# A change to a kernel

A Trainium2 kernel in raw Bass. Each change is traced through the code before it is run; then its result is given, and at the end why.

## The inputs

From the reference program:

~~~python
kernel_name = 'mk_adaln_ffn_d2_seqx_r4_25aa64'
~~~

The reference program's inputs, by name, type and shape:

~~~text
x: float32 [32, 64, 1024]
itok_B_0_15: int32 [32]
L0_cond_weight: float32 [16, 1024, 1024]
L0_ffn_W_base: float32 [1024, 1024]
L0_ffn_b_base: float32 [1024]
L0_ffn_W_router: float32 [8, 1024]
L0_ffn_lora_A: float32 [8, 16, 1024]
L0_ffn_lora_B: float32 [8, 1024, 16]
L1_cond_weights: float32 [16, 64, 64]
L1_ffn_up: float32 [16, 64, 256]
L1_ffn_down: float32 [16, 256, 64]
L1_ffn_perm: int32 [1024]
~~~

## The kernel

This version passes the check below. Parts that the changes do not touch are left out, as marked.

~~~python
from contextlib import ExitStack
import concourse.bass as bass
from concourse import mybir
F32 = mybir.dt.float32
F32R = mybir.dt.float32r
I32 = mybir.dt.int32
ALU = mybir.AluOpType
ACT = mybir.ActivationFunctionType
AX_X = mybir.AxisListType.X
P = 128
SEQS, TOK, D = 32, 64, 1024
IDS = 16
EXPERTS, RANK = 8, 16
HEADS, HD, HIDDEN = 16, 64, 256
ER = EXPERTS * RANK
AR = ER + EXPERTS
KT = D // P
SQ = 32
PAIRS = SEQS // 2
GSEQ = 8
GP = GSEQ // 2
GROUPS = SEQS // GSEQ
GT = GSEQ * TOK
STEPS = KT
LAST = GROUPS * STEPS
XBUF = 4
HALF = D // 2
BIG = -3.0e38
SEQ_BITS = 5
CS = KT // 2
SPLIT_ORDER = (0, 1, 4, 2, 3, 5, 6, 7)
C_SLOT = 13
GATHERS = range(PAIRS // 4, PAIRS // 4 + KT)
def build(nc, xT, x_seq, ids, adapters, w_base, b_base, lora_a_router, lora_b, mix, up, down, perm, out):
    ctx = ExitStack()
    with ctx:
        def sem(name):
            return ctx.enter_context(nc.semaphore(name))
        start = (nc.sbuf_base + P - 1) // P * P
        used = [0]
        def region(kib):
            used[0] += int(kib * 1024)
            return start + used[0] - int(kib * 1024)
        def at(offset, name, shape, dt=F32):
            return nc.alloc_sbuf_tensor_at(name, shape, dt, offset=offset)
        weights_at = region(64)
# ... lines 47 to 50 left out
        c_lo = at(c_at, "c_lo", [P, KT, SEQS * TOK], F32R)
        split_at = region(32)
        base_rows = at(split_at, "base_rows", [P, KT, KT, P])
        c_hi = at(split_at, "c_hi", [P, KT, GT], F32R)
        b_hi = at(split_at + 4 * 4096, "b_hi", [P, KT, P], F32R)
        hw_hi = at(split_at + 5 * 4096, "hw_hi", [P, 2 * GT], F32R)
        out_sb = at(split_at + 6 * 4096, "out_sb", [P, GT])
        c_hi_slots = at(split_at, "c_hi_slots", [P, (C_SLOT + 2) * GT], F32R)
        act_last = at(weights_at, "act_last", [P, 4, GT])
        x1_last = at(weights_at + 8192, "x1_last", [P, GT])
        y_hi_last = at(weights_at + 10240, "y_hi_last", [P, GT], F32R)
        y_lo_last = at(weights_at + 12288, "y_lo_last", [P, GT], F32R)
        x_in_at = region(8)
        x_in = at(x_in_at, "x_in", [P, 2, 2, KT, TOK])
        up_raw = at(x_in_at, "up_raw", [P, HIDDEN])
        up_hi = at(x_in_at + 2048, "up_hi", [P, HIDDEN], F32R)
        up_lo = at(x_in_at + 4096, "up_lo", [P, HIDDEN], F32R)
        down_sb = at(x_in_at + 6144, "down_sb", [P, 2, 2, 2, HD])
        c_tok_at = region(8)
# ... lines 70 to 79 left out
        placed = at(c_tok_at + 2816, "placed", [SEQS, 4 * SEQS])
        ones = at(c_tok_at + 1152, "ones", [SEQS, P])
        counts = at(c_tok_at + 2048, "counts", [1, 2, 2, PAIRS])
        lists = at(c_tok_at + 3328, "lists", [1, 4 * SEQS], I32)
        sooner = at(c_tok_at + 384, "sooner", [1, SEQS])
        equal = at(c_tok_at + 1024, "equal", [1, SEQS])
        cut = at(c_tok_at + 1792, "cut", [1, 2], I32)
        c_pair = at(c_tok_at + 4096, "c_pair", [P, KT, P])
        act_sb = at(c_tok_at, "act_sb", [P, 4, GT])
        ar_at = region(4.25)
        ar_sb = at(ar_at, "ar_sb", [P, KT, AR])
        y_hi = at(ar_at, "y_hi", [P, GT], F32R)
        y_lo = at(ar_at + 2048, "y_lo", [P, GT], F32R)
        hw_at, b_at = region(8), region(4)
        hw_t = at(hw_at, "hw_t", [P, SEQS * TOK])
        hw_lo = at(hw_at, "hw_lo", [P, SEQS * TOK], F32R)
        b_rows = at(b_at, "b_rows", [P, KT, ER])
        b_lo = at(b_at, "b_lo", [P, KT, P], F32R)
        xres = at(region(8), "xres", [P, XBUF, GT])
        x1_tok = at(region(2), "x1_tok", [P, GT])
        mix_at = region(4)
        mix_sb = at(mix_at, "mix_sb", [P, 2, GP, HD])
# ... lines 102 to 109 left out
        row_out = at(region(0.03125), "row_out", [P, KT], I32)
# ... lines 111 to 117 left out
        wide = [ctx.enter_context(nc.psum_tensor(f"wide{i}", [P, 2, GT], F32)) for i in range(2)]
        bank4 = ctx.enter_context(nc.psum_tensor("bank4", [P, GT], F32))
        y_wide = ctx.enter_context(nc.psum_tensor("y_wide", [P, 2, GT], F32))
        bank7 = ctx.enter_context(nc.psum_tensor("bank7", [P, GT], F32))
# ... lines 122 to 131 left out
        half_ps = banks[3]
        ids_in, sort_ids_in, perm_in, ar_in, b_in, bias_in, mix_in, up_in = (
            sem(n) for n in ("ids_in", "sort_ids_in", "perm_in", "ar_in", "b_in", "bias_in", "mix_in", "up_in"))
        base_in = [sem(f"base_in{j}") for j in range(KT)]
        x_in_in = [sem(f"x_in_in{i}") for i in range(2)]
        slot_in = [[sem(f"slot_in{z}_{k}") for k in range(KT)] for z in range(2)]
        xres_in = [sem(f"xres_in{i}") for i in range(XBUF)]
        stored = sem("stored")
        down_in = [sem(f"down_in{i}") for i in range(2)]
        waited = sem("waited")
        mix_ready, mix_begun, down_begun, half_kept = (
            sem(n) for n in ("mix_ready", "mix_begun", "down_begun", "half_kept"))
        ident_ok, consts, number_ok, sorting, placed_ok, sorted_done, order_ok = (
            sem(n) for n in ("ident_ok", "consts", "number_ok", "sorting", "placed_ok", "sorted_done", "order_ok"))
        loads_ok = sem("loads_ok")
        rows_ok, row_in_step, row_out_step = (sem(n) for n in ("rows_ok", "row_in_step", "row_out_step"))
        b_tr, b_hi_ok, b_ok, base_tr, base_turned, base_hi_ok, base_ok = (
            sem(n) for n in ("b_tr", "b_hi_ok", "b_ok", "base_tr", "base_turned", "base_hi_ok", "base_ok"))
        block_done, c_tok_ok, turn_done, c_pair_ok, c_kept, last_kept = (
            sem(n) for n in ("block_done", "c_tok_ok", "turn_done", "c_pair_ok", "c_kept", "last_kept"))
        router_done, gap_ok, tanh_ok, chain, hw_ok, hw_tr_done, hw_t_ok = (
            sem(n) for n in ("router_done", "gap_ok", "tanh_ok", "chain", "hw_ok", "hw_tr_done", "hw_t_ok"))
        part_used, c_hi_ok, c_lo_ok, hw_hi_ok, hw_lo_ok, up_hi_ok, up_ok = (
            sem(n) for n in ("part_used", "c_hi_ok", "c_lo_ok", "hw_hi_ok", "hw_lo_ok", "up_hi_ok", "up_ok"))
        c_done, x1_ok, tr_done, x1_tok_ok, y_done, y_hi_ok, y_ok = (
            sem(n) for n in ("c_done", "x1_ok", "tr_done", "x1_tok_ok", "y_done", "y_hi_ok", "y_ok"))
        u_done, act_ok, d_done, fin_ok = (sem(n) for n in ("u_done", "act_ok", "d_done", "fin_ok"))
# ... lines 159 to 161 left out
        def over_steps(eng, step, first=2):
            for j in range(first):
                step(0, j)
            with eng.Fori(0, GROUPS - 1) as g:
                for j in range(first, STEPS + first):
                    step(g + j // STEPS, j % STEPS)
            for j in range(first, STEPS):
                step(GROUPS - 1, j)
        def last_seqs(eng):
            return [eng.value_load(order[0:1, 2, (z + 1) * PAIRS - 1:(z + 1) * PAIRS], min_val=0, max_val=SEQS - 1)
                    for z in range(2)]
        def c_bank(g, j):
            return second_ps if early(g, j, 2) and j == 1 else c_ps
        def early(g, j, n):
            return isinstance(g, int) and g * STEPS + j < n
        def halved(g, j):
            return not late(g, j, XBUF)
        def late(g, j, n):
            return isinstance(g, int) and g * STEPS + j >= LAST - n
        def act_of(g, j):
            return act_last if late(g, j, 3) and j % 2 == 1 else act_sb
        def d_bank(g, j):
            return last_d_ps if late(g, j, 1) else d_ps
        def y_split(g, j):
            return (y_hi_last, y_lo_last) if late(g, j, 1) else (y_hi, y_lo)
        def c_hi_of(g, part):
            if part == 0:
                return c_hi_slots[:, bass.ds((g % 2) * (C_SLOT * GT), 2 * GT)].rearrange("p (k t) -> p k t", t=GT)
            return c_hi[:, part * KT // CS:(part + 1) * KT // CS, :]
        def c_hi_row(g, k):
            if k < KT // CS:
                return c_hi_slots[:, bass.ds((g % 2) * (C_SLOT * GT) + k * GT, GT)]
            return c_hi[:, k, :]
        def hw_slot(g):
            return bass.ds((g % 2) * GT, GT)
        block = ctx.enter_context(nc.Block(no_gpsimd_drain=True))
        @block.sync
        def _(sp):
            sp.dma_start(perm_sb[:, :], perm).then_inc(perm_in, 16)
            sp.dma_start(my_id[:, :], ids.rearrange("(s a) -> s a", a=1)).then_inc(sort_ids_in, 16)
            sp.dma_start(ids_sb[:, :], ids.rearrange("(a s) -> a s", a=1)).then_inc(ids_in, 16)
            sp.wait_ge(order_ok, 1)
            def of_order(row, t, z, most):
                return sp.value_load(order[0:1, row, bass.ds(t + z * PAIRS, 1)], min_val=0, max_val=most)
            def load_pair(t):
                which = [of_order(1, t, z, IDS - 1) for z in range(2)]
                changed = None if isinstance(t, int) and t == 0 else [of_order(3, t, z, 1) for z in range(2)]
                def rows(z, k):
                    sp.dma_start(ring[:, k, z, :], adapters[bass.ds(which[z], 1), k * P:(k + 1) * P, :]
                                 .rearrange("a p o -> p (a o)")).then_inc(slot_in[z][k], 16)
                def rows_of(lists):
                    for k in range(KT):
                        if changed is not None:
                            sp.wait_ge(block_done, (t - 1) * KT + k + 1)
                        for z in lists:
                            rows(z, k)
                if changed is None:
                    rows_of((0,))
                    return
                if isinstance(t, int) and t == 1:
                    with sp.If(changed[0]):
                        for k in range(KT):
                            rows(1, k)
                            sp.wait_ge(block_done, k + 1)
                            rows(0, k)
                    with sp.Else():
                        for k in range(KT):
                            rows(1, k)
                    return
                with sp.If(changed[0]):
                    with sp.If(changed[1]):
                        rows_of((0, 1))
                    with sp.Else():
                        rows_of((0,))
                with sp.Else():
                    with sp.If(changed[1]):
                        rows_of((1,))
            load_pair(0)
            load_pair(1)
            with sp.Fori(1, PAIRS // 2) as i:
                load_pair(i * 2)
                load_pair(i * 2 + 1)
            def load_up(j):
                for head in range(2):
                    sp.dma_start(up_raw[head * HD:(head + 1) * HD, :],
                                 up[:, (2 * j + head) * HIDDEN:(2 * j + head + 1) * HIDDEN]).then_inc(up_in, 16)
            def load_down(j):
                sp.dma_start(down_sb[:, j % 2, :, :, :], down[:, 2 * j:2 * j + 2, :, :]).then_inc(down_in[j % 2], 16)
            def load_mix(g, p):
                which = [sp.value_load(ids_sb[0:1, bass.ds(g * GSEQ + 2 * p + z, 1)], min_val=0, max_val=IDS - 1)
                         for z in range(2)]
                for z in range(2):
                    sp.dma_start(mix_sb[z * TOK:(z + 1) * TOK, bass.ds(g % 2, 1), p, :],
                                 mix[bass.ds(which[z], 1), :, :].rearrange("a c d -> c a d")).then_inc(mix_in, 16)
            sp.wait_ge(ids_in, 16)
            for p in range(GP):
                load_mix(0, p)
            sp.wait_ge(block_done, PAIRS * KT)
            load_up(0)
            load_down(0)
            load_down(1)
            def step(g, j):
                g1, j1 = g + (j + 1) // STEPS, (j + 1) % STEPS
                sp.wait_ge(up_ok, g * STEPS + j + 1)
                load_up(j1)
                if 2 <= j < 2 + GP and not (isinstance(g, int) and g == GROUPS - 1):
                    if j == 2:
                        sp.wait_ge(mix_ready, g + 1)
                    load_mix(g + 1, j - 2)
                sp.wait_ge(d_done, g * STEPS + j)
                load_down(j1)
            sp.wait_ge(up_ok, 1)
            load_up(1)
            with sp.Fori(0, GROUPS - 1) as g:
                for j in range(1, STEPS + 1):
                    step(g + j // STEPS, j % STEPS)
# ... lines 278 to 280 left out
        def _(pool):
            def on_its_own():
                pool.sem_inc(waited, 1)
            def gather(dst, table, rows, signal):
                pool.indirect_dma_start(dst, None, table, bass.IndirectOffsetOnAxis(ap=rows, axis=0)) \
                    .then_inc(signal, 16)
            def next_row(rows, stepped, j, n):
                pool.tensor_scalar(rows[:, j:j + 1], rows[:, j:j + 1], 1, None, ALU.add).then_inc(stepped, 1)
                pool.wait_ge(stepped, n + 1)
                on_its_own()
# ... lines 291 to 309 left out
            def keep_pair(t):
                seqs = [pool.value_load(order[0:1, 2, bass.ds(t + z * PAIRS, 1)], min_val=0, max_val=SEQS - 1)
                        for z in range(2)]
                pool.wait_ge(c_pair_ok, t * 2 + 2)
                on_its_own()
                for z in range(2):
                    pool.tensor_copy(c_all[:, :, bass.ds(seqs[z] * TOK, TOK)], c_pair[:, :, z * TOK:(z + 1) * TOK]) \
                        .then_inc(c_kept, 1)
# ... lines 318 to 324 left out
            pool.wait_ge(rows_ok, 2)
            for s in range(XBUF):
                next_row(row_in, row_in_step, s, s)
                gather(xres[:, s, :], x_rows, row_in[:, s:s + 1], xres_in[s])
            def store(g, j, src):
                pool.indirect_dma_start(out_rows, bass.IndirectOffsetOnAxis(ap=row_out[:, j:j + 1], axis=0),
                                        src, None).then_inc(stored, 16)
            def finish(g, j):
                b, nj = j % XBUF, (j + XBUF) % STEPS
                next_row(row_out, row_out_step, j, g * STEPS + j)
                refills = not late(g, j, XBUF)
                if refills:
                    next_row(row_in, row_in_step, nj, g * STEPS + j + XBUF)
                pool.wait_ge(fin_ok, g * STEPS + j + 1)
                on_its_own()
                if refills:
                    gather(xres[:, b, :], x_rows, row_in[:, nj:nj + 1], xres_in[b])
                store(g, j, out_sb[:, :] if refills else xres[:, b, :])
            with pool.Fori(0, GROUPS - 1) as g:
                for j in range(STEPS):
                    finish(g, j)
            for j in range(STEPS):
                finish(GROUPS - 1, j)
            pool.wait_ge(stored, LAST * 16)
        @block.tensor
        def _(pe):
            def transposes(dst, srcs, signal):
                for i, src in enumerate(srcs):
                    last = pe.transpose(dst[i // 4][:, (i % 4) * P:(i % 4 + 1) * P], src, ident[:, :])
                last.then_inc(signal, 1)
            def landings(t):
                return [pe.value_load(order[0:1, 4, bass.ds(t + z * PAIRS, 1)], min_val=16, max_val=16 * PAIRS)
                        for z in range(2)]
            def adapter_blocks(i, half, ks, landed):
                for k in ks:
                    if k == 0:
                        pe.wait_ge(x_in_in[half], i * 32 + 32)
                    for z in range(2):
                        pe.wait_ge(slot_in[z][k], landed[z])
                    for h in range(2):
                        for z in range(2):
                            last = pe.matmul(acc[half][h][z * TOK:(z + 1) * TOK, :], x_in[:, half, z, k, :],
                                             ring[:, k, z, h * HALF:(h + 1) * HALF],
                                             start=(k == 0), stop=(k == KT - 1), skip_group_check=True)
                    last.then_inc(block_done, 1)
            def twin_blocks(ks):
                for k in ks:
                    if k == 0:
                        pe.wait_ge(x_in_in[0], 32)
                    pe.wait_ge(slot_in[0][k], 16)
                    for h in range(2):
                        for z in range(2):
                            last = pe.matmul(acc[0][h][z * TOK:(z + 1) * TOK, :], x_in[:, 0, z, k, :],
                                             ring[:, k, 0, h * HALF:(h + 1) * HALF],
                                             start=(k == 0), stop=(k == KT - 1), skip_group_check=True)
                    last.then_inc(block_done, 1)
            def turn(t):
                pe.wait_ge(c_tok_ok, 2)
                transposes(turn_ps, [c_tok[:, k * P:(k + 1) * P] for k in range(KT)], turn_done)
            def router(t):
                pe.wait_ge(c_pair_ok, t * 2 + 2)
                for k in range(KT):
                    for z in range(2):
                        toks = slice(z * TOK, (z + 1) * TOK)
                        last = pe.matmul(router_ps[toks, 0:AR], c_pair[:, k, toks], ar_sb[:, k, :],
                                         start=(k == 0), stop=(k == KT - 1), skip_group_check=True)
                last.then_inc(router_done, 1)
            def turn_hw(t):
                pe.wait_ge(hw_ok, t + 1)
                for z in range(2):
                    half = slice(z * ER // 2, (z + 1) * ER // 2)
                    last = pe.matmul(hw_ps[half, 0:P], hw[:, half], ident[:, :], start=True, stop=True,
                                     skip_group_check=True)
                last.then_inc(hw_tr_done, 1)
            def turn_base(j):
                pe.wait_ge(base_in[j], 16)
                if j >= 2:
                    pe.wait_ge(base_turned, j - 1)
                transposes(base_ps[j % 2], [base_rows[:, j, k, :] for k in range(KT)], base_tr)
            def pair(i, half):
                t = i * 2 + half
                landed = landings(t)
                adapter_blocks(i, half, range(0, 5), landed)
                turn_hw(t - 2)
                router(t - 1)
                adapter_blocks(i, half, range(5, 8), landed)
# ... lines 411 to 422 left out
            landed = landings(1)
            adapter_blocks(0, 1, range(0, 5), landed)
            router(0)
            adapter_blocks(0, 1, range(5, 8), landed)
            with pe.Fori(1, PAIRS // 2 - 1) as i:
                pair(i, 0)
                pair(i, 1)
            pair(PAIRS // 2 - 1, 0)
            landed = landings(PAIRS - 1)
            adapter_blocks(PAIRS // 2 - 1, 1, range(0, 5), landed)
            turn_hw(PAIRS - 3)
            router(PAIRS - 2)
            pe.wait_ge(b_in, KT * 16)
            transposes(b_ps, [b_rows[:, j, :] for j in range(KT)], b_tr)
            adapter_blocks(PAIRS // 2 - 1, 1, range(5, 8), landed)
            turn_hw(PAIRS - 2)
            turn(PAIRS - 1)
            router(PAIRS - 1)
            def base_leads(g, j, part):
                if part == 0 and not early(g, j, 3):
                    pe.wait_ge(x1_ok, g * STEPS + j)
                if j == 0:
                    pe.wait_ge(c_hi_ok, g * CS + part + 1)
                for k in range(part * KT // CS, (part + 1) * KT // CS):
                    for w in range(2):
                        pe.matmul(c_bank(g, j)[:, :], base_t[:, j, w, k, :],
                                  c_hi_row(g, k), start=(k == 0 and w == 0), stop=False)
            def base_lows(g, j, part):
                if j == 0:
                    pe.wait_ge(c_lo_ok, g * CS + part + 1)
                for k in range(part * KT // CS, (part + 1) * KT // CS):
                    last = pe.matmul(c_bank(g, j)[:, :], base_t[:, j, 0, k, :], c_lo[:, k, bass.ds(g * GT, GT)],
                                     start=False, stop=False)
                if j == STEPS - 1:
                    last.then_inc(part_used, 1)
            def base(g, j, part):
                base_leads(g, j, part)
                base_lows(g, j, part)
            def lora(g, j):
                if j == 0:
                    pe.wait_ge(hw_hi_ok, g + 1)
                pe.matmul(c_bank(g, j)[:, :], b_hi[:, j, :], hw_hi[:, hw_slot(g)], start=False, stop=False)
                pe.matmul(c_bank(g, j)[:, :], b_lo[:, j, :], hw_hi[:, hw_slot(g)], start=False, stop=False)
                if j == 0:
                    pe.wait_ge(hw_lo_ok, g + 1)
                pe.matmul(c_bank(g, j)[:, :], b_hi[:, j, :], hw_lo[:, bass.ds(g * GT, GT)],
                          start=False, stop=True).then_inc(c_done, 1)
            def to_tokens(j, ps):
                transposes([ps], [xres[:, j % XBUF, p * P:(p + 1) * P] for p in range(GP)], tr_done)
            def mix_tokens(g, j, x1_tok=x1_tok):
                pe.wait_ge(x1_tok_ok, g * STEPS + j + 1)
                if j == 0:
                    pe.wait_ge(mix_ready, g + 1)
                pe.sem_inc(mix_begun, 1)
                for p in range(GP):
                    for z in range(2):
                        rows = slice(z * TOK, (z + 1) * TOK)
                        for h in range(2):
                            last = pe.matmul(y_wide[h * HD:(h + 1) * HD, z, p * TOK:(p + 1) * TOK],
                                             x1_tok[rows, p * P + h * HD:p * P + (h + 1) * HD],
                                             mix_now[rows, p, :], start=True, stop=True, skip_group_check=True)
                last.then_inc(y_done, 1)
            def up_heads(g, j):
                pe.wait_ge(up_hi_ok, g * STEPS + j + 1)
                pe.wait_ge(y_hi_ok, g * STEPS + j + 1)
                y_hi, y_lo = y_split(g, j)
                for m in range(2):
                    if m == 1 and not early(g, j, 1) and not late(g, j, 3):
                        pe.wait_ge(half_kept, g * STEPS + j)
                    for n, (w, y) in enumerate(((up_hi, y_hi), (up_lo, y_hi), (up_hi, y_lo))):
                        if m == 0 and n == 1:
                            pe.wait_ge(up_ok, g * STEPS + j + 1)
                        if m == 0 and n == 2:
                            pe.wait_ge(y_ok, g * STEPS + j + 1)
                        for head in range(2):
                            rows = slice(head * HD, (head + 1) * HD)
                            last = pe.matmul(u_ps[2 * m + head][:, :], w[rows, m * P:(m + 1) * P], y[rows, :],
                                             start=(n == 0), stop=(n == 2))
                    last.then_inc(u_done, 1)
            def down_halves(g, j):
                pe.wait_ge(down_in[j % 2], (g * (STEPS // 2) + j // 2 + 1) * 16)
                if not early(g, j, 1):
                    pe.wait_ge(fin_ok, g * STEPS + j)
                pe.wait_ge(act_ok, (g * STEPS + j) * 4 + 4)
                pe.sem_inc(down_begun, 1)
                for m in range(2):
# ... lines 509 to 515 left out
            def down_heads(g, j):
# ... lines 517 to 519 left out
                for m in range(2):
                    pe.wait_ge(act_ok, (g * STEPS + j) * 4 + 2 * m + 2)
                    for head in range(2):
                        last = pe.matmul(d_bank(g, j)[head * HD:(head + 1) * HD, :], down_sb[:, j % 2, head, m, :],
# ... lines 524 to 543 left out
            def second_step():
                lora(0, 1)
                pe.wait_ge(x1_ok, 1)
                to_tokens(0, tr_ps)
                base(0, 2, 0)
                mix_tokens(0, 0)
                base(0, 2, 1)
            def third_step():
                base(0, 2, 2)
                base(0, 2, 3)
                lora(0, 2)
                pe.wait_ge(y_ok, 1)
                mix_tokens(0, 1)
                up_heads(0, 0)
            def last_steps():
                g = GROUPS - 1
                up_heads(g, 5)
                mix_tokens(g, 6)
                pe.wait_ge(x1_ok, LAST)
                to_tokens(7, last_d_ps)
                down_heads(g, 4)
                pe.wait_ge(y_ok, LAST - 1)
                mix_tokens(g, 7, x1_last)
                up_heads(g, 6)
                down_heads(g, 5)
                up_heads(g, 7)
                down_heads(g, 6)
                down_heads(g, 7)
            def step(g, j):
                if early(g, j, 1):
                    first_step()
                    return
                if early(g, j, 2):
                    second_step()
                    return
                if early(g, j, 3):
                    third_step()
                    return
                if early(g, j, 6) and j == 5:
                    pe.wait_ge(base_ok, KT)
                g1, j1 = (g, j - 1) if j >= 1 else (g - 1, STEPS - 1)
                g2, j2 = (g, j - 2) if j >= 2 else (g - 1, STEPS + j - 2)
                g3, j3 = (g, j - 3) if j >= 3 else (g - 1, STEPS + j - 3)
                for part in range(CS):
                    base(g, j, part)
                lora(g, j)
                if late(g, j, 1):
                    last_steps()
                    return
                down_halves(g3, j3)
                if not early(g1, j1, 1):
                    pe.wait_ge(y_ok, g * STEPS + j - 1)
                mix_tokens(g1, j1)
                up_heads(g2, j2)
            over_steps(pe, step, 6)
        @block.scalar
        def _(act):
            act.dma_start(all_ids[:, :], ids.rearrange("(a s) -> a s", a=1).broadcast_to([SEQS, SEQS])) \
                .then_inc(sort_ids_in, 16)
            act.dma_start(ar_sb[:, :, :], lora_a_router.rearrange("(k p) e -> p k e", p=P)).then_inc(ar_in, 16)
            def out_of_acc(t, half):
                act.wait_ge(block_done, (t + 1) * KT)
                nc.scalar.copy(c_tok[:, 0:HALF], acc[half][0][:, :]).then_inc(c_tok_ok, 1)
            def turned(t):
                act.wait_ge(turn_done, 1)
                act.wait_ge(c_kept, t * 2 + 2)
                nc.scalar.copy(c_pair[:, 0:KT // 2, :], turn_ps[0][:, :].rearrange("p (k t) -> p k t", t=P)) \
                    .then_inc(c_pair_ok, 1)
            def keep_last(half, seqs):
                for z in range(2):
                    nc.scalar.copy(c_all[:, half * KT // 2:(half + 1) * KT // 2, bass.ds(seqs[z] * TOK, TOK)],
                                   turn_ps[half][:, :].rearrange("p (k z t) -> p k z t", z=2, t=TOK)[:, :, z, :]) \
                        .then_inc(last_kept, 1)
            def tanh(t):
                act.wait_ge(gap_ok, t + 1)
                nc.scalar.activation(th, gap, ACT.Tanh, scale=0.5).then_inc(tanh_ok, 1)
            def base_leading(j):
                act.wait_ge(block_done, (PAIRS - 1) * KT + j + 1)
                nc.scalar.copy(base_t[:, j, 0, :, :], base_rows[:, j, :, :]).then_inc(base_hi_ok, 1)
            def load_x(t, half):
                for z in range(2):
                    seq = act.value_load(order[0:1, 2, bass.ds(t + z * PAIRS, 1)], min_val=0, max_val=SEQS - 1)
                    act.dma_start(x_in[:, half, z, :, :],
                                  x_seq[bass.ds(seq, 1), :, :, :].rearrange("a p k t -> p (a k) t")) \
                        .then_inc(x_in_in[half], 16)
            def next_x(t, half):
                act.wait_ge(block_done, (t + 1) * KT)
                load_x(t + 2, half)
            act.wait_ge(order_ok, 1)
            load_x(0, 0)
            load_x(1, 1)
            for j in range(KT):
                act.wait_ge(base_tr, j + 1)
                for h in range(2):
                    last = nc.scalar.copy(base_rows[:, j, h * KT // 2:(h + 1) * KT // 2, :],
                                          base_ps[j % 2][h][:, :].rearrange("p (k o) -> p k o", o=P))
                last.then_inc(base_turned, 1)
            for t in range(2):
                next_x(t, t)
                tanh(t)
            with act.Fori(1, PAIRS // 2 - 1) as i:
                for half in range(2):
                    next_x(i * 2 + half, half)
                    tanh(i * 2 + half)
            for j in range(0, 5):
                base_leading(j)
            tanh(PAIRS - 2)
            act.wait_ge(b_tr, 1)
            act.wait_ge(base_ok, 3)
            for h in range(2):
                last = nc.scalar.copy(b_hi[:, h * KT // 2:(h + 1) * KT // 2, :],
                                      b_ps[h][:, :].rearrange("p (j o) -> p j o", o=P))
            last.then_inc(b_hi_ok, 1)
            for j in range(5, 7):
                base_leading(j)
            seqs = last_seqs(act)
            out_of_acc(PAIRS - 1, 1)
            turned(PAIRS - 1)
            keep_last(0, seqs)
            def c_leading(g, part):
                ks = slice(part * KT // CS, (part + 1) * KT // CS)
                if part > 0 and not (isinstance(g, int) and g == 0):
                    act.wait_ge(part_used, (g - 1) * CS + part + 1)
                nc.scalar.copy(c_hi_of(g, part), c_all[:, ks, bass.ds(g * GT, GT)]).then_inc(c_hi_ok, 1)
            def hw_leading(g):
                nc.scalar.copy(hw_hi[:, hw_slot(g)], hw_t[:, bass.ds(g * GT, GT)]).then_inc(hw_hi_ok, 1)
            def gelu(g, j, i):
                act.wait_ge(u_done, (g * STEPS + j) * 2 + i // 2 + 1)
                nc.scalar.activation(act_of(g, j)[:, i, :], u_ps[i][:, :], ACT.Gelu).then_inc(act_ok, 1)
            def x1_tokens(way, x1_tok, ps):
                act.wait_ge(tr_done, way + 1)
                nc.scalar.copy(x1_tok[:, :], ps[:, :]).then_inc(x1_tok_ok, 1)
            def up_leading(g, j):
                act.wait_ge(up_in, (g * STEPS + j) * 32 + 32)
                nc.scalar.copy(up_hi[:, :], up_raw[:, :]).then_inc(up_hi_ok, 1)
            def y_leading(g, j):
                act.wait_ge(y_done, g * STEPS + j + 1)
                nc.scalar.copy(y_split(g, j)[0][:, :].rearrange("f (p z t) -> f p z t", z=2, t=TOK), y_ps)                     .then_inc(y_hi_ok, 1)
            def mix_here(g):
                act.wait_ge(mix_in, (g + 1) * (GSEQ * 16))
                nc.scalar.copy(mix_now[:, :, :], mix_sb[:, bass.ds(g % 2, 1), :, :].rearrange("c a p d -> c (a p) d")) \
                    .then_inc(mix_ready, 1)
            def step(g, j):
                g1, j1 = (g, j - 1) if j >= 1 else (g - 1, STEPS - 1)
                if early(g, j, 1):
                    act.wait_ge(base_ok, 5)
                    act.wait_ge(c_kept, PAIRS * 2)
                    act.wait_ge(last_kept, 4)
                    for part in range(CS):
                        c_leading(g, part)
                    tanh(PAIRS - 1)
                    base_leading(7)
                    up_leading(g, j)
                    act.wait_ge(base_ok, 6)
                    act.wait_ge(hw_t_ok, PAIRS * 2)
                    hw_leading(g)
                    mix_here(g)
                    return
                if early(g, j, 2):
                    x1_tokens(0, x1_tok, tr_ps)
                    y_leading(g1, j1)
                    return
                g2, j2 = (g, j - 2) if j >= 2 else (g - 1, STEPS + j - 2)
                splits = j == STEPS - 1 and not late(g, j, 1)
                if splits:
                    for part in range(1, CS):
                        c_leading(g + 1, part)
                gelu(g2, j2, 0)
                gelu(g2, j2, 1)
                if late(g, j, 1):
                    y_leading(g1, j1)
                    x1_tokens(1, x1_last, last_d_ps)
                gelu(g2, j2, 2)
                if not late(g, j, 1):
                    y_leading(g1, j1)
                if j == 0:
                    mix_here(g)
                gelu(g2, j2, 3)
                up_leading(g1, j1)
                if j == 5 and not late(g, j, STEPS):
                    hw_leading(g + 1)
                    act.wait_ge(base_ok, KT)
                    c_leading(g + 1, 0)
            over_steps(act, step)
            y_leading(GROUPS - 1, STEPS - 1)
            for i in range(4):
                gelu(GROUPS - 1, STEPS - 2, i)
            up_leading(GROUPS - 1, STEPS - 1)
            for i in range(4):
                gelu(GROUPS - 1, STEPS - 1, i)
        @block.vector
        def _(dve):
            LINKS = 13
            n_sort = [0]
            def sorted_by(ins):
                n_sort[0] += 1
                ins.then_inc(sorting, 1)
                dve.wait_ge(sorting, n_sort[0])
# ... lines 742 to 786 left out
            for rows in (row_in, row_out):
                nc.vector.tensor_scalar(rows[:, :], perm_sb[:, :], GROUPS, -1, ALU.mult, ALU.add).then_inc(rows_ok, 1)
            dve.wait_ge(consts, 1)
            def out_of_acc(t, half):
                dve.wait_ge(block_done, (t + 1) * KT)
                nc.vector.tensor_copy(c_tok[:, HALF:D], acc[half][1][:, :]).then_inc(c_tok_ok, 1)
            def turn_pair(t, half):
                dve.wait_ge(block_done, (t + 1) * KT)
                dve.wait_ge(c_kept, t * 2 + 2)
                for q in range(P // SQ):
                    for r in range(P // SQ):
                        last = nc.vector.transpose(
                            c_pair[r * SQ:(r + 1) * SQ, :, q * SQ:(q + 1) * SQ],
                            wide[half][q * SQ:(q + 1) * SQ, :, :]
                            .rearrange("p h (k r f) -> p (h k) r f", k=KT // 2, f=SQ)[:, :, r, :])
                last.then_inc(c_pair_ok, 2)
            def turned(t):
                dve.wait_ge(turn_done, 1)
                dve.wait_ge(c_kept, t * 2 + 2)
                nc.vector.tensor_copy(c_pair[:, KT // 2:KT, :],
                                      turn_ps[1][:, :].rearrange("p (k t) -> p k t", t=P)) \
                    .then_inc(c_pair_ok, 1)
            def route(t):
                n = [0]
                def link(ins):
                    n[0] += 1
                    ins.then_inc(chain, 1)
                    dve.wait_ge(chain, t * LINKS + n[0])
# ... lines 815 to 841 left out
            def hw_turned(t, hw_ps=hw_ps):
                seqs = [dve.value_load(order[0:1, 2, bass.ds(t + z * PAIRS, 1)], min_val=0, max_val=SEQS - 1)
                        for z in range(2)]
                dve.wait_ge(hw_tr_done, t + 1)
                for z in range(2):
                    nc.vector.tensor_copy(hw_t[:, bass.ds(seqs[z] * TOK, TOK)], hw_ps[:, z * TOK:(z + 1) * TOK]) \
                        .then_inc(hw_t_ok, 1)
            def keep_last(half, seqs):
                for z in range(2):
                    nc.vector.tensor_copy(c_all[:, half * KT // 2:(half + 1) * KT // 2, bass.ds(seqs[z] * TOK, TOK)],
                                          turn_ps[half][:, :].rearrange("p (k z t) -> p k z t", z=2, t=TOK)[:, :, z, :]) \
                        .then_inc(last_kept, 1)
            def base_rest(j):
                dve.wait_ge(base_hi_ok, j + 1)
                nc.vector.tensor_tensor(base_t[:, j, 1, :, :], base_rows[:, j, :, :],
                                        base_t[:, j, 0, :, :].bitcast(F32), ALU.subtract).then_inc(base_ok, 1)
            def pair(t, half):
                turn_pair(t, half)
                hw_turned(t - 1)
                route(t)
# ... lines 862 to 885 left out
            dve.wait_ge(bias_in, KT * 16)
            def c_rest(g, part):
                ks = slice(part * KT // CS, (part + 1) * KT // CS)
                dve.wait_ge(c_hi_ok, g * CS + part + 1)
                nc.vector.tensor_tensor(c_lo[:, ks, bass.ds(g * GT, GT)], c_all[:, ks, bass.ds(g * GT, GT)],
                                        c_hi_of(g, part).bitcast(F32), ALU.subtract).then_inc(c_lo_ok, 1)
            def hw_rest(g):
                dve.wait_ge(hw_hi_ok, g + 1)
                nc.vector.tensor_tensor(hw_lo[:, bass.ds(g * GT, GT)], hw_t[:, bass.ds(g * GT, GT)],
                                        hw_hi[:, hw_slot(g)].bitcast(F32), ALU.subtract).then_inc(hw_lo_ok, 1)
            def layer0_out(g, j):
                b = j % XBUF
                dve.wait_ge(c_done, g * STEPS + j + 1)
                dve.wait_ge(xres_in[b], (g * (STEPS // XBUF) + j // XBUF + 1) * 16)
                nc.vector.scalar_tensor_tensor(out=xres[:, b, :], in0=c_bank(g, j)[:, :], scalar=bias[:, j:j + 1],
                                               in1=xres[:, b, :], op0=ALU.add, op1=ALU.add).then_inc(x1_ok, 1)
            def up_rest(g, j):
                dve.wait_ge(up_hi_ok, g * STEPS + j + 1)
                nc.vector.tensor_tensor(up_lo[:, :], up_raw[:, :], up_hi[:, :].bitcast(F32),
                                        ALU.subtract).then_inc(up_ok, 1)
            def y_rest(g, j):
                dve.wait_ge(y_hi_ok, g * STEPS + j + 1)
                y_hi, y_lo = y_split(g, j)
                nc.vector.tensor_tensor(y_lo[:, :].rearrange("f (p z t) -> f p z t", z=2, t=TOK), y_ps,
                                        y_hi[:, :].bitcast(F32).rearrange("f (p z t) -> f p z t", z=2, t=TOK),
                                        ALU.subtract).then_inc(y_ok, 1)
            def result(g, j):
                b, n = j % XBUF, g * STEPS + j
                to = xres[:, b, :] if late(g, j, XBUF) else out_sb[:, :]
                dve.wait_ge(d_done, n + 1)
                if early(g, j, 1):
                    dve.wait_ge(base_ok, 7)
                elif not late(g, j, XBUF):
                    dve.wait_ge(stored, n * 16)
                if halved(g, j):
                    nc.vector.tensor_tensor(xres[:, b, :], half_ps[:, :], xres[:, b, :], ALU.add).then_inc(half_kept, 1)
                    dve.wait_ge(half_kept, n + 1)
                nc.vector.tensor_tensor(to, d_bank(g, j)[:, :], xres[:, b, :], ALU.add).then_inc(fin_ok, 1)
            def x1_turned(g, j):
                b = j % XBUF
                dve.wait_ge(x1_ok, g * STEPS + j + 1)
                dve.wait_ge(y_done, g * STEPS + j)
                for q in range(P // SQ):
                    for f in range(P // SQ):
                        last = nc.vector.transpose(
                            x1_tok[q * SQ:(q + 1) * SQ, :].rearrange("p (c f) -> p c f", f=P)[:, :, f * SQ:(f + 1) * SQ],
                            xres[f * SQ:(f + 1) * SQ, b, :].rearrange("p (c q t) -> p c q t", c=GP, t=SQ)[:, :, q, :])
                last.then_inc(x1_tok_ok, 1)
            def step(g, j):
                g1, j1 = (g, j - 1) if j >= 1 else (g - 1, STEPS - 1)
                g3, j3 = (g, j - 3) if j >= 3 else (g - 1, STEPS + j - 3)
                if early(g, j, 1):
                    route(PAIRS - 1)
                    base_rest(SPLIT_ORDER[5])
                    c_rest(g, 0)
                    hw_turned(PAIRS - 1, last_hw_ps)
                    c_rest(g, 1)
                    c_rest(g, 2)
                    hw_rest(g)
                    c_rest(g, 3)
                    layer0_out(g, j)
                    return
                if j == STEPS - 1 and not late(g, j, 1):
                    c_rest(g + 1, 1)
                layer0_out(g, j)
                if early(g, j, 2):
                    up_rest(g1, j1)
                    y_rest(g1, j1)
                    x1_turned(g, j)
                    return
                if late(g, j, 1):
                    y_rest(g1, j1)
                    up_rest(g1, j1)
                    result(g3, j3)
                    return
                if j == STEPS - 1:
                    result(g3, j3)
                    c_rest(g + 1, 2)
                    c_rest(g + 1, 3)
                    y_rest(g1, j1)
                    x1_turned(g, j)
                    up_rest(g1, j1)
                    return
                if not early(g, j, 3):
                    result(g3, j3)
                x1_turned(g, j)
                up_rest(g1, j1)
                y_rest(g1, j1)
                if early(g, j, 4):
                    base_rest(SPLIT_ORDER[j + 4])
                if j == 5 and not late(g, j, STEPS):
                    hw_rest(g + 1)
                    c_rest(g + 1, 0)
            over_steps(dve, step, 5)
            y_rest(GROUPS - 1, STEPS - 1)
            up_rest(GROUPS - 1, STEPS - 1)
            result(GROUPS - 1, STEPS - 3)
            result(GROUPS - 1, STEPS - 2)
            result(GROUPS - 1, STEPS - 1)
def kernel(x, itok_B_0_15, L0_cond_weight, L0_ffn_W_base, L0_ffn_b_base, L0_ffn_W_router, L0_ffn_lora_A,
           L0_ffn_lora_B, L1_cond_weights, L1_ffn_up, L1_ffn_down, L1_ffn_perm):
    import numpy as np
    import concourse.bacc as bacc
    from concourse.bass_utils import run_bass_kernel_spmd
    x, L0_cond_weight, lora_a, lora_b, router, up, down = (
# ... lines 991 to 1007 left out
    args = [nc.dram_tensor(f"{k}_dram", a.shape, mybir.dt.from_np(a.dtype), kind="ExternalInput").ap()
            for k, a in arrays.items()]
    out = nc.dram_tensor("out_dram", (D, SEQS * TOK), F32, kind="ExternalOutput").ap()
# ... lines 1011 to 1014 left out
~~~

## The check

Each version is built for the chip and then run in the instruction-level simulator with its race detector on. The run must end, and the outputs must be finite and agree with the reference within bounds. A version can fail by a data race, a semaphore race, a deadlock, NaN or inf, wrong values, a read of memory that it has not written, or a refusal by the build. The simulator fills memory that was never written with NaN and refuses most reads of bytes that still belong to an earlier tile.

## Change 1, to the kernel above

~~~diff
--- before.py
+++ after.py
@@ -57,6 +57,9 @@
         out_sb = at(split_at + 6 * 4096, "out_sb", [P, GT])
         c_hi_slots = at(split_at, "c_hi_slots", [P, (C_SLOT + 2) * GT], F32R)
         act_last = at(weights_at, "act_last", [P, 4, GT])
+        up_last = [at(weights_at + 14336, "up_raw_last", [P, HIDDEN]),
+                   at(weights_at + 16384, "up_hi_last", [P, HIDDEN], F32R),
+                   at(weights_at + 17408, "up_lo_last", [P, HIDDEN], F32R)]
         x1_last = at(weights_at + 8192, "x1_last", [P, GT])
         y_hi_last = at(weights_at + 10240, "y_hi_last", [P, GT], F32R)
         y_lo_last = at(weights_at + 12288, "y_lo_last", [P, GT], F32R)
@@ -86,6 +89,7 @@
         cut = at(c_tok_at + 1792, "cut", [1, 2], I32)
         c_pair = at(c_tok_at + 4096, "c_pair", [P, KT, P])
         act_sb = at(c_tok_at, "act_sb", [P, 4, GT])
+        x1_early = act_sb[:, 3, :]
         ar_at = region(4.25)
         ar_sb = at(ar_at, "ar_sb", [P, KT, AR])
         y_hi = at(ar_at, "y_hi", [P, GT], F32R)
@@ -139,8 +143,8 @@
         stored = sem("stored")
         down_in = [sem(f"down_in{i}") for i in range(2)]
         waited = sem("waited")
-        mix_ready, mix_begun, down_begun, half_kept = (
-            sem(n) for n in ("mix_ready", "mix_begun", "down_begun", "half_kept"))
+        mix_ready, mix_begun, down_begun, half_kept, x1_first_ok = (
+            sem(n) for n in ("mix_ready", "mix_begun", "down_begun", "half_kept", "x1_first_ok"))
         ident_ok, consts, number_ok, sorting, placed_ok, sorted_done, order_ok = (
             sem(n) for n in ("ident_ok", "consts", "number_ok", "sorting", "placed_ok", "sorted_done", "order_ok"))
         loads_ok = sem("loads_ok")
@@ -192,6 +196,8 @@
             if k < KT // CS:
                 return c_hi_slots[:, bass.ds((g % 2) * (C_SLOT * GT) + k * GT, GT)]
             return c_hi[:, k, :]
+        def up_split(g, j):
+            return up_last if late(g, j, 1) else (up_raw, up_hi, up_lo)
         def hw_slot(g):
             return bass.ds((g % 2) * GT, GT)
         block = ctx.enter_context(nc.Block(no_gpsimd_drain=True))
@@ -241,7 +247,7 @@
             with sp.Fori(1, PAIRS // 2) as i:
                 load_pair(i * 2)
                 load_pair(i * 2 + 1)
-            def load_up(j):
+            def load_up(j, up_raw=up_raw):
                 for head in range(2):
                     sp.dma_start(up_raw[head * HD:(head + 1) * HD, :],
                                  up[:, (2 * j + head) * HIDDEN:(2 * j + head + 1) * HIDDEN]).then_inc(up_in, 16)
@@ -262,8 +268,12 @@
             load_down(1)
             def step(g, j):
                 g1, j1 = g + (j + 1) // STEPS, (j + 1) % STEPS
-                sp.wait_ge(up_ok, g * STEPS + j + 1)
-                load_up(j1)
+                if late(g, j, 2):
+                    sp.wait_ge(c_done, LAST - STEPS + 3)
+                    load_up(j1, up_last[0])
+                else:
+                    sp.wait_ge(up_ok, g * STEPS + j + 1)
+                    load_up(j1)
                 if 2 <= j < 2 + GP and not (isinstance(g, int) and g == GROUPS - 1):
                     if j == 2:
                         sp.wait_ge(mix_ready, g + 1)
@@ -331,8 +341,9 @@
                                         src, None).then_inc(stored, 16)
             def finish(g, j):
                 b, nj = j % XBUF, (j + XBUF) % STEPS
-                next_row(row_out, row_out_step, j, g * STEPS + j)
                 refills = not late(g, j, XBUF)
+                for n in [j] if refills else range(j, STEPS) if late(g, j, XBUF) and j == XBUF else []:
+                    next_row(row_out, row_out_step, n, g * STEPS + n)
                 if refills:
                     next_row(row_in, row_in_step, nj, g * STEPS + j + XBUF)
                 pool.wait_ge(fin_ok, g * STEPS + j + 1)
@@ -432,10 +443,10 @@
             adapter_blocks(PAIRS // 2 - 1, 1, range(0, 5), landed)
             turn_hw(PAIRS - 3)
             router(PAIRS - 2)
+            adapter_blocks(PAIRS // 2 - 1, 1, range(5, 8), landed)
+            turn_hw(PAIRS - 2)
             pe.wait_ge(b_in, KT * 16)
             transposes(b_ps, [b_rows[:, j, :] for j in range(KT)], b_tr)
-            adapter_blocks(PAIRS // 2 - 1, 1, range(5, 8), landed)
-            turn_hw(PAIRS - 2)
             turn(PAIRS - 1)
             router(PAIRS - 1)
             def base_leads(g, j, part):
@@ -470,7 +481,10 @@
             def to_tokens(j, ps):
                 transposes([ps], [xres[:, j % XBUF, p * P:(p + 1) * P] for p in range(GP)], tr_done)
             def mix_tokens(g, j, x1_tok=x1_tok):
-                pe.wait_ge(x1_tok_ok, g * STEPS + j + 1)
+                if early(g, j, 1):
+                    pe.wait_ge(x1_first_ok, 1)
+                else:
+                    pe.wait_ge(x1_tok_ok, g * STEPS + j)
                 if j == 0:
                     pe.wait_ge(mix_ready, g + 1)
                 pe.sem_inc(mix_begun, 1)
@@ -483,10 +497,15 @@
                                              mix_now[rows, p, :], start=True, stop=True, skip_group_check=True)
                 last.then_inc(y_done, 1)
             def up_heads(g, j):
+                _, up_hi, up_lo = up_split(g, j)
+                if late(g, j, 1):
+                    pe.wait_ge(act_ok, (g * STEPS + j) * 4 - 2)
                 pe.wait_ge(up_hi_ok, g * STEPS + j + 1)
                 pe.wait_ge(y_hi_ok, g * STEPS + j + 1)
                 y_hi, y_lo = y_split(g, j)
                 for m in range(2):
+                    if m == 1 and late(g, j, 1):
+                        pe.wait_ge(act_ok, (g * STEPS + j) * 4)
                     if m == 1 and not early(g, j, 1) and not late(g, j, 3):
                         pe.wait_ge(half_kept, g * STEPS + j)
                     for n, (w, y) in enumerate(((up_hi, y_hi), (up_lo, y_hi), (up_hi, y_lo))):
@@ -553,7 +572,7 @@
                 base(0, 2, 3)
                 lora(0, 2)
                 pe.wait_ge(y_ok, 1)
-                mix_tokens(0, 1)
+                mix_tokens(0, 1, x1_early)
                 up_heads(0, 0)
             def last_steps():
                 g = GROUPS - 1
@@ -648,16 +667,16 @@
             for j in range(0, 5):
                 base_leading(j)
             tanh(PAIRS - 2)
+            for j in range(5, 7):
+                base_leading(j)
+            seqs = last_seqs(act)
+            out_of_acc(PAIRS - 1, 1)
             act.wait_ge(b_tr, 1)
             act.wait_ge(base_ok, 3)
             for h in range(2):
                 last = nc.scalar.copy(b_hi[:, h * KT // 2:(h + 1) * KT // 2, :],
                                       b_ps[h][:, :].rearrange("p (j o) -> p j o", o=P))
             last.then_inc(b_hi_ok, 1)
-            for j in range(5, 7):
-                base_leading(j)
-            seqs = last_seqs(act)
-            out_of_acc(PAIRS - 1, 1)
             turned(PAIRS - 1)
             keep_last(0, seqs)
             def c_leading(g, part):
@@ -672,8 +691,9 @@
                 nc.scalar.activation(act_of(g, j)[:, i, :], u_ps[i][:, :], ACT.Gelu).then_inc(act_ok, 1)
             def x1_tokens(way, x1_tok, ps):
                 act.wait_ge(tr_done, way + 1)
-                nc.scalar.copy(x1_tok[:, :], ps[:, :]).then_inc(x1_tok_ok, 1)
+                nc.scalar.copy(x1_tok[:, :], ps[:, :]).then_inc(x1_first_ok if way == 0 else x1_tok_ok, 1)
             def up_leading(g, j):
+                up_raw, up_hi, _ = up_split(g, j)
                 act.wait_ge(up_in, (g * STEPS + j) * 32 + 32)
                 nc.scalar.copy(up_hi[:, :], up_raw[:, :]).then_inc(up_hi_ok, 1)
             def y_leading(g, j):
@@ -720,6 +740,8 @@
                     mix_here(g)
                 gelu(g2, j2, 3)
                 up_leading(g1, j1)
+                if late(g, j, 1):
+                    up_leading(g, j)
                 if j == 5 and not late(g, j, STEPS):
                     hw_leading(g + 1)
                     act.wait_ge(base_ok, KT)
@@ -728,7 +750,6 @@
             y_leading(GROUPS - 1, STEPS - 1)
             for i in range(4):
                 gelu(GROUPS - 1, STEPS - 2, i)
-            up_leading(GROUPS - 1, STEPS - 1)
             for i in range(4):
                 gelu(GROUPS - 1, STEPS - 1, i)
         @block.vector
@@ -900,6 +921,7 @@
                 nc.vector.scalar_tensor_tensor(out=xres[:, b, :], in0=c_bank(g, j)[:, :], scalar=bias[:, j:j + 1],
                                                in1=xres[:, b, :], op0=ALU.add, op1=ALU.add).then_inc(x1_ok, 1)
             def up_rest(g, j):
+                up_raw, up_hi, up_lo = up_split(g, j)
                 dve.wait_ge(up_hi_ok, g * STEPS + j + 1)
                 nc.vector.tensor_tensor(up_lo[:, :], up_raw[:, :], up_hi[:, :].bitcast(F32),
                                         ALU.subtract).then_inc(up_ok, 1)
@@ -921,10 +943,11 @@
                     nc.vector.tensor_tensor(xres[:, b, :], half_ps[:, :], xres[:, b, :], ALU.add).then_inc(half_kept, 1)
                     dve.wait_ge(half_kept, n + 1)
                 nc.vector.tensor_tensor(to, d_bank(g, j)[:, :], xres[:, b, :], ALU.add).then_inc(fin_ok, 1)
-            def x1_turned(g, j):
+            def x1_turned(g, j, x1_tok=x1_tok):
                 b = j % XBUF
                 dve.wait_ge(x1_ok, g * STEPS + j + 1)
-                dve.wait_ge(y_done, g * STEPS + j)
+                if not early(g, j, 2):
+                    dve.wait_ge(y_done, g * STEPS + j)
                 for q in range(P // SQ):
                     for f in range(P // SQ):
                         last = nc.vector.transpose(
@@ -941,8 +964,8 @@
                     hw_turned(PAIRS - 1, last_hw_ps)
                     c_rest(g, 1)
                     c_rest(g, 2)
+                    c_rest(g, 3)
                     hw_rest(g)
-                    c_rest(g, 3)
                     layer0_out(g, j)
                     return
                 if j == STEPS - 1 and not late(g, j, 1):
@@ -950,13 +973,14 @@
                 layer0_out(g, j)
                 if early(g, j, 2):
                     up_rest(g1, j1)
+                    x1_turned(g, j, x1_early)
                     y_rest(g1, j1)
-                    x1_turned(g, j)
                     return
                 if late(g, j, 1):
                     y_rest(g1, j1)
                     up_rest(g1, j1)
                     result(g3, j3)
+                    up_rest(g, j)
                     return
                 if j == STEPS - 1:
                     result(g3, j3)
@@ -978,7 +1002,6 @@
                     c_rest(g + 1, 0)
             over_steps(dve, step, 5)
             y_rest(GROUPS - 1, STEPS - 1)
-            up_rest(GROUPS - 1, STEPS - 1)
             result(GROUPS - 1, STEPS - 3)
             result(GROUPS - 1, STEPS - 2)
             result(GROUPS - 1, STEPS - 1)
~~~

### Trace

1. Hunks in order.
 - `up_last`: three 1 KiB tiles at weights_at + 14336, 16384 and 17408.
 - `x1_early = act_sb[:, 3, :]`, bytes c_tok_at + 6144 to 8192.
 - New semaphore `x1_first_ok`; helper `up_split`.
 - Sync queue: `load_up` takes a buffer; `step` under `late(g, j, 2)` waits on `c_done` instead of `up_ok`.
 - Pool `finish`: row_out columns 4..7 of the last group advance together at j = 4.
 - PE: `b_ps` transposes move after the last adapter blocks and `turn_hw`.
 - PE `mix_tokens`: counts shift by one; step 0 uses `x1_first_ok`.
 - PE `up_heads`: new `act_ok` waits for the last step; `third_step` reads `x1_early`.
 - ACT: the `b_hi` copy moves after `out_of_acc`; `x1_tokens` signals by way; `up_leading` for step 31 moves into the late step.
 - DVE: `up_rest` moves likewise; `x1_turned` takes a destination and drops a wait for step 1; `hw_rest` and `c_rest(g, 3)` swap.

2. Do the `up_last` bytes still serve as weights? The declaration of base_t is left out. Its shape in use, [j, 2, KT, P] of four bytes, gives 8192 bytes per j, and the 64 KiB weights region fits it. up_raw_last (14336..15360) then falls in j = 1, up_hi_last and up_lo_last (16384..18432) in j = 2. y_lo_last ends at 12288 + 2048 = 14336, so no overlap. `sp.wait_ge(c_done, LAST - STEPS + 3)` is 27, which counts step 26 = (3, 2). That is the last reader of j = 2. ACT and DVE write hi and lo only behind the DMA. Memory is ordered.

3. x1_early lies over the second half of c_pair. The DVE writes it in step 1 after `layer0_out` waits `c_done` 2, which PE reaches after router(15). Earlier Pool reads of c_pair are behind `c_kept`. PE reads it in `mix_tokens(0, 1, x1_early)`. The next writer is gelu(0, 0, 3), which waits for `u_done` 2, signalled by `up_heads(0, 0)`, issued after that mix. The Trainium skill's TensorE page has matmuls completing in program order, so this closes. The dropped `y_done` wait protected x1_tok, which step 1 no longer writes. Step 2 waits for y_done 2.

4. `x1_tok_ok` counts: x1_turned at step n gives the n-th increment, n = 1..30. Mix 1 waits for 1, mix 30 for 30, mix 31 for 31, the last coming from ACT. ACT's increment needs `tr_done` 2 from to_tokens(7), which PE issues after mix 30. No false meeting there.

5. row_out: at finish(3, 4), columns 4..7 advance with counts 28..31 in order. Their earlier reader, store 23, must be complete. Pool passed fin_ok 28 before; result(3, 3) is not late for XBUF (27 < 28) and waited `stored` 27*16. Closed.

6. b_ps move: can PE, ACT and DVE block? ACT base_leading(5), (6) and out_of_acc need only block_done. PE gives b_tr without waiting for ACT's b_hi. turn(15) waits for c_tok_ok 2. No cycle in the printed lines. Whether b_ps and turn_ps share banks is in the omitted lines 122 to 131, and the DVE order is in 862 to 885; not judged.

7. `up_heads` for step 31: `act_ok` 31*4 - 2 = 122 covers gelu(30) 0 and 1, so u_ps[0] and u_ps[1] are free. 124 covers the others before m = 1. This replaces the order that ACT's late up_leading gave. Deadlock? Sync's load 31 needs d_done 29, from down_heads(3, 4), whose printed waits are act_ok 114 and 116, given in ACT step 30. ACT then reaches up_leading(31) and DVE up_rest(31); PE gets y_ok 31 from y_rest(30) earlier in that DVE step. No cycle is printed.

8. DVE swap: c_rest(0, 3) needs c_hi_ok 4, given before hw_hi_ok. first_step is left out; the swap waits on nothing later. Harmless on what is printed.

9. The semaphore of the uploads: `up_in` is one semaphore. Each load adds 32. ACT's `act.wait_ge(up_in, (g * STEPS + j) * 32 + 32)` for step 30 is 992. Loads 0..30 give exactly 992; load 31 raises it to 1024. Formerly load 31 waited for `up_ok` 31, and up_rest(30) runs after up_leading(30) consumed 992, so load 31 could not contribute. Now it waits only for c_done 27. Question: does something else order load 31 after load 30 has landed?

10. Sync program: step(3, 5) waits up_ok 30, issues load 30, waits d_done 24 + 5 = 29, issues load_down(6). Step(3, 6) waits c_done 27, already true, then issues load 31. So the only gate between the two is d_done 29 (lines 278 to 280 are left out, but `late` and the load for j1 = 7 need this step).

11. What does d_done 29 imply? It is for step (3, 4), done by `down_heads(g, 4)` in last_steps. PE before that does up_heads(5): up_hi_ok 30, up_ok 30, y_hi_ok and y_ok 30; mix 6: x1_tok_ok 30; to_tokens(7): x1_ok 32. ACT gives act_ok 116 in step 30, and up_leading(30) comes only at the end of ACT step 31. DVE gives x1_ok 32 at the start of its step 31, before up_rest(30). None of these needs load 30's data. Bank reuse in down_heads could add a fin_ok wait, but fin_ok 28 is earlier still; its lines 517 to 519 are not visible.

12. Does issuing both on one queue order them? The Trainium skill's DMA page says completion is not FIFO per issuing engine, and that two DMAs in flight sharing one semaphore can let the first's wait be met by the second's early increments. So `up_in >= 992` can be met by part of load 31 while part of load 30 is still flying; ACT would then read up_raw too early. The kernel elsewhere splits such cases: down_in by j % 2, x_in_in by half, xres_in by slot.

13. In simulated time load 30 probably lands well before d_done 29, so values would be right. The order is time, not a wait, and the check looks for a wait that different increments can meet.

14. Forecast: the memory moves and other counts hold on the printed lines; the single fault is `up_in`, with loads 30 and 31 unordered. A semaphore race is expected to be reported at ACT's wait for 992. The residual doubts are an unseen wait in down_heads and the omitted bank map.

Verdict before the run: it fails with a semaphore race (chance of passing: 30 in 100).

### Result

The version failed with a semaphore race.

~~~text
SemaphoreRace: SP (I-1410) increments semaphore 107:up_in from 992 to 1008 and is not ordered after Activation (I-5062)'s wait for it >= 992, which can be met by SP (I-1405) (incremented it to 976), SP (I-1406) (incremented it to 992) and also by SP (I-1406) (incremented it to 992) and this update: on hardware the wait may pass after either.
~~~

## Trying a fix

Steps 9 to 12 of the trace already found it: SP's I-1405 and I-1406 are load 30's halves, I-1410 is load 31's first half, and I-5062 is the wait in `up_leading` for 992. Load 31 needs its own semaphore; waiting for load 30's consumption instead would give up the early load.

~~~diff
--- before.py
+++ after.py
@@ -144,4 +144,5 @@
         down_in = [sem(f"down_in{i}") for i in range(2)]
         waited = sem("waited")
+        up_last_in = sem("up_last_in")
         mix_ready, mix_begun, down_begun, half_kept, x1_first_ok = (
             sem(n) for n in ("mix_ready", "mix_begun", "down_begun", "half_kept", "x1_first_ok"))
@@ -248,8 +249,8 @@
                 load_pair(i * 2)
                 load_pair(i * 2 + 1)
-            def load_up(j, up_raw=up_raw):
+            def load_up(j, up_raw=up_raw, landed=up_in):
                 for head in range(2):
                     sp.dma_start(up_raw[head * HD:(head + 1) * HD, :],
-                                 up[:, (2 * j + head) * HIDDEN:(2 * j + head + 1) * HIDDEN]).then_inc(up_in, 16)
+                                 up[:, (2 * j + head) * HIDDEN:(2 * j + head + 1) * HIDDEN]).then_inc(landed, 16)
             def load_down(j):
                 sp.dma_start(down_sb[:, j % 2, :, :, :], down[:, 2 * j:2 * j + 2, :, :]).then_inc(down_in[j % 2], 16)
@@ -271,5 +272,5 @@
                 if late(g, j, 2):
                     sp.wait_ge(c_done, LAST - STEPS + 3)
-                    load_up(j1, up_last[0])
+                    load_up(j1, up_last[0], up_last_in)
                 else:
                     sp.wait_ge(up_ok, g * STEPS + j + 1)
@@ -695,5 +696,8 @@
             def up_leading(g, j):
                 up_raw, up_hi, _ = up_split(g, j)
-                act.wait_ge(up_in, (g * STEPS + j) * 32 + 32)
+                if late(g, j, 1):
+                    act.wait_ge(up_last_in, 32)
+                else:
+                    act.wait_ge(up_in, (g * STEPS + j) * 32 + 32)
                 nc.scalar.copy(up_hi[:, :], up_raw[:, :]).then_inc(up_hi_ok, 1)
             def y_leading(g, j):
~~~

Loads 0 to 30 alone now raise `up_in`, to 992, so only load 30's two halves can complete that wait. Load 31's halves raise `up_last_in` to 32, which only `up_leading` of step 31 awaits. The new risk is one more semaphore; the printed names stay below the 256 on the core, of which some are reserved. A second fault behind the first, in the omitted bank map or `down_heads`, is possible, but the printed waits for the other moves close. Chance of passing: 85 in 100.

The patched version passed the check.

The run confirms that giving load 31 its own semaphore removes the reported race and that the check finds nothing else; the patched version was not run on a chip. It cures the fault: load 30's count closes without load 31, whose early issue stays. It costs one more semaphore. "Load 31 needs its own semaphore" is too strict: a wait on SP for `up_in` 992 before load 31 would order load 31's increments after the counted ones without waiting for load 30's consumption. That was not tried. No hunk was tested alone.

## Why change 1 failed

The rule for a wait on a count decides the case: an increment that the wait did not count is safe if it is ordered after the wait, or after the increments that were counted. Before the change `up_ok` 31 gave the first order; `c_done` 27 and `d_done` 29 give neither.

A run on the chip could give wrong values: early engine completions of load 31 may fill the count while part of load 30 is in flight.

The trace in hindsight. Step 9 decided it, with steps 10 to 12, and those steps hold. The threshold that the message shows is the one step 9 computed; step 9's 1024 is the count after both halves of load 31, where the message stops at the first. Step 11's "fin_ok 28 is earlier still" rests on left-out lines of `down_heads`; the result settles that doubt, since no such line supplies the missing order. Steps 6 and 8 left the bank map, the DVE order and `first_step` unjudged; the patched version leaves those lines alone and passes, which settles them for the simulator only.

To carry over. When a change drops or replaces a wait ahead of an increment, for instance to issue a DMA earlier, check whether an earlier wait counts on the same semaphore, and whether anything left still places the later increment after that wait or after the increments which that wait counts.
